# A change to a kernel

A Trainium2 kernel in raw Bass. Each change is traced through the code before it is run; then its result is given, and at the end why.

## The inputs

From the reference program:

~~~python
kernel_name = 'mk_prb_d2_jaxref_r4_2d12f4'
~~~

The reference program's inputs, by name, type and shape:

~~~text
L0_attn_x: float32 [1, 2048, 512]
L0_attn_Wqkv: float32 [512, 1536]
L0_attn_bqkv: float32 [1536]
L0_attn_Wo: float32 [512, 512]
L0_attn_bo: float32 [512]
L0_ffn_Wg: float32 [2, 512]
L0_ffn_W0a: float32 [1024, 512]
L0_ffn_b0a: float32 [1024]
L0_ffn_W0b: float32 [512, 1024]
L0_ffn_b0b: float32 [512]
L0_ffn_W1a: float32 [1024, 512]
L0_ffn_b1a: float32 [1024]
L0_ffn_W1b: float32 [512, 1024]
L0_ffn_b1b: float32 [512]
L1_attn_log_decay: float32 [16]
L1_attn_Wq: float32 [512, 512]
L1_attn_Wk: float32 [512, 512]
L1_attn_Wv: float32 [512, 512]
L1_attn_Wo: float32 [512, 512]
L1_attn_Wg1: float32 [512, 32]
L1_attn_Wg2: float32 [32, 512]
L1_attn_norm_w: float32 [512]
L1_ffn_w1: float32 [1408, 512]
L1_ffn_w2: float32 [1408, 512]
L1_ffn_w3: float32 [512, 1408]
~~~

## The kernel

This version passes the check below. Parts that the changes do not touch are left out, as marked.

~~~python
from contextlib import ExitStack
import numpy as np
import concourse.bass as bass
from concourse import mybir
F32 = mybir.dt.float32
F32R = mybir.dt.float32r
BF16 = mybir.dt.bfloat16
U32, I32 = mybir.dt.uint32, mybir.dt.int32
ALU = mybir.AluOpType
ACT = mybir.ActivationFunctionType
AX = mybir.AxisListType
P = 128
T = 2048
D = 512
KT = D // P
CH = 512
NCH = T // CH
NH = 16
HD = D // NH
HPG = P // HD
TT = CH // P
QT = T // P
NT = QT + 1
FH = 1024
# ... lines 25 to 28 left out
NEG = -1e30
class Stage:
# ... lines 31 to 38 left out
    def sb(self, name, shape, dt=F32):
        return self.stack.enter_context(self.nc.sbuf_tensor(f"{self.name}_{name}", shape, dt))
    def ps(self, name, shape):
        return self.stack.enter_context(self.nc.psum_tensor(f"{self.name}_{name}", shape, F32))
# ... lines 43 to 53 left out
class Chain:
    def __init__(self, eng, sem, base):
        self.eng, self.sem, self.base, self.n = eng, sem, base, 0
    def link(self, ins):
        self.n += 1
        ins.then_inc(self.sem, 1)
        self.eng.wait_ge(self.sem, self.base + self.n)
def wait_alone(pool, sem, value, passed):
    pool.wait_ge(sem, value)
# ... lines 63 to 75 left out
class WeightSplit:
    def __init__(self, st, width, pieces, depth=4, stage=None):
        if stage is None:
            stage = [st.sb(f"wstage{i}", [P, width])[:] for i in range(depth)]
        self.pieces, self.stage, self.depth = pieces, stage, len(stage)
        self.loaded = [st.sem(f"w_loaded{i}") for i in range(self.depth)]
        self.hi_done = st.sem("w_hi_done")
        self.lo_done = st.sem("w_lo_done")
    def load(self, eng, j):
        src, hi, lo = self.pieces[j]
        if j >= self.depth:
            eng.wait_ge(self.lo_done, j - self.depth + 1)
        eng.dma_start(self.stage[j % self.depth][:, 0:src.shape[-1]], src).then_inc(self.loaded[j % self.depth], 16)
    def load_all(self, eng):
        for j in range(len(self.pieces)):
            self.load(eng, j)
    def hi(self, act, j):
        src, hi, lo = self.pieces[j]
        act.wait_ge(self.loaded[j % self.depth], 16 * (j // self.depth + 1))
        act.activation(hi, self.stage[j % self.depth][:, 0:src.shape[-1]], ACT.Copy).then_inc(self.hi_done, 1)
    def hi_by(self, pool, j):
        src, hi, lo = self.pieces[j]
        pool.wait_ge(self.loaded[j % self.depth], 16 * (j // self.depth + 1))
        pool.tensor_copy(hi, self.stage[j % self.depth][:, 0:src.shape[-1]]).then_inc(self.hi_done, 1)
    def hi_all(self, act):
        for j in range(len(self.pieces)):
            self.hi(act, j)
    def lo(self, eng, j):
        src, hi, lo = self.pieces[j]
        eng.wait_ge(self.hi_done, j + 1)
        eng.tensor_tensor(lo, self.stage[j % self.depth][:, 0:src.shape[-1]], hi.bitcast(F32),
                          ALU.subtract).then_inc(self.lo_done, 1)
    def lo_all(self, eng):
        for j in range(len(self.pieces)):
            self.lo(eng, j)
    def wait(self, pe, n=None):
        pe.wait_ge(self.lo_done, len(self.pieces) if n is None else n)
class Quantizer:
    WIDTH = GH // 2
    PIECES = D * GH // P // WIDTH
    def __init__(self, st, weights):
# ... lines 117 to 123 left out
        self.cut, self.made, self.stored = st.sem("q_cut"), st.sem("q_made"), st.sem("q_stored")
    def run(self, pool):
        pieces = [0, 0]
        adds = [0]
        def step(ins):
            ins.then_inc(self.summed, 1)
            adds[0] += 1
            pool.wait_ge(self.summed, adds[0])
        def magnitude(out, x):
            step(pool.tensor_scalar(self.above[:], x, 0.0, 2.0, ALU.max, ALU.mult))
            step(pool.tensor_tensor(out, self.above[:], x, ALU.subtract))
        def add(acc, x):
            step(pool.tensor_tensor(acc, acc, x, ALU.add))
        def fold(buf, n):
            while n > 1:
                add(buf[:, 0:n // 2], buf[:, n - n // 2:n])
# ... lines 140 to 142 left out
        def load(src, k):
            pool.dma_start(self.raw[k % 2][:], pieces_of(src)[k]).then_inc(self.loaded[k % 2], 16)
            pieces[k % 2] += 1
        for j, (w_d, q_d, sums_d) in enumerate(self.weights):
            load(w_d, 0)
            load(w_d, 1)
            for k in range(self.PIECES):
                pool.wait_ge(self.loaded[k % 2], pieces[k % 2] * 16)
                if k == 0:
                    magnitude(self.below[:], self.raw[0][:])
                else:
                    magnitude(self.raw[k % 2][:], self.raw[k % 2][:])
                    add(self.below[:], self.raw[k % 2][:])
                if k + 2 < self.PIECES:
                    load(w_d, k + 2)
            load(w_d, 0)
            load(w_d, 1)
# ... lines 160 to 166 left out
            for i, half in enumerate((0.5, -0.5)):
                pool.tensor_scalar(self.thr[:, i:i + 1], self.total[:, 0:1], 1.0 / (D * GH), 1e-8, ALU.mult, ALU.add
                                   ).then_inc(self.thr_set, 1)
                pool.wait_ge(self.thr_set, 4 * j + 2 * i + 1)
                pool.tensor_scalar(self.thr[:, i:i + 1], self.thr[:, i:i + 1], half, None, ALU.mult
                                   ).then_inc(self.thr_set, 1)
                pool.wait_ge(self.thr_set, 4 * j + 2 * i + 2)
            for k in range(self.PIECES):
                n = j * self.PIECES + k
                pool.wait_ge(self.loaded[k % 2], pieces[k % 2] * 16)
                if n:
                    pool.wait_ge(self.made, n)
# ... lines 179 to 185 left out
                pool.tensor_tensor(self.out[:], self.above[:], self.below[:], ALU.subtract).then_inc(self.made, 1)
                pool.wait_ge(self.made, n + 1)
                pool.dma_start(pieces_of(q_d)[k], self.out[:].bitcast(F32)).then_inc(self.stored, 16)
                if k + 2 < self.PIECES:
                    load(w_d, k + 2)
        pool.wait_ge(self.stored, len(self.weights) * self.PIECES * 16)
def three_passes(pe, out, wh, wl, xh, xl, first, last):
    pe.matmul(out, wh, xh, start=first, stop=False)
    pe.matmul(out, wh, xl, start=False, stop=False)
    return pe.matmul(out, wl, xh, start=False, stop=last)
def rsqrt_newton(dve, chain, out, tmp, root, var, eps):
    chain.link(dve.reciprocal(out, root))
    newton_step(dve, chain, out, tmp, var, eps)
def newton_step(dve, chain, out, tmp, var, eps):
    chain.link(dve.tensor_tensor(tmp, out, out, ALU.mult))
    chain.link(dve.scalar_tensor_tensor(out=tmp, in0=var, scalar=eps, in1=tmp, op0=ALU.add, op1=ALU.mult))
    chain.link(dve.tensor_scalar(tmp, tmp, -0.5, 1.5, ALU.mult, ALU.add))
    chain.link(dve.tensor_tensor(out, out, tmp, ALU.mult))
class TokenNorm:
    LINKS = 5
    def __init__(self, st, x, xh, xl, ident, turned_out, eps, raw=None):
        self.raw = x if raw is None else raw
        self.x, self.xh, self.xl, self.ident, self.out, self.eps = x, xh, xl, ident, turned_out, eps
# ... lines 209 to 213 left out
        self.normed, self.turned = st.sem("ln_normed"), st.sem("ln_turned")
        self.xh_ready, self.xl_ready = st.sem("ln_xh_ready"), st.sem("ln_xl_ready")
    def stats(self, dve, c, arrived):
        for t in range(TT):
            arrived(t)
            if t == 0 and c:
                dve.wait_ge(self.counted, c * TT)
            dve.bn_stats(self.halves[:, t, :], self.raw[c % 2][:, t, :]).then_inc(self.halved, 1)
        for t in range(TT):
            dve.wait_ge(self.halved, c * TT + t + 1)
            dve.bn_aggr(self.mv[c % 2][:, t, :], self.halves[:, t, :]).then_inc(self.counted, 1)
    def take_root(self, act, c):
        act.wait_ge(self.counted, (c + 1) * TT)
        if c:
            act.wait_ge(self.newton, c * self.LINKS)
        act.activation(self.root[:], self.mv[c % 2][:, :, 1], ACT.Sqrt, bias=self.eps[:, 0:1]).then_inc(self.root_ready, 1)
    def normalize(self, dve, c):
        dve.wait_ge(self.root_ready, c + 1)
        if c:
            dve.wait_ge(self.normed, c * TT)
        chain = Chain(dve, self.newton, c * self.LINKS)
        rsqrt_newton(dve, chain, self.inv[:], self.tmp[:], self.root[:], self.mv[c % 2][:, :, 1], LN_EPS)
        assert chain.n == self.LINKS
        for t in range(TT):
            dve.tensor_scalar(self.x[c % 2][:, t, :], self.raw[c % 2][:, t, :], self.mv[c % 2][:, t, 0:1], self.inv[:, t:t + 1],
                              ALU.subtract, ALU.mult).then_inc(self.normed, 1)
    def turn(self, pe, c):
        if c:
            pe.wait_ge(self.xl_ready, c * KT)
# ... lines 243 to 258 stand in the diff
        self.cst = st.sb("cst", [P, 3, P])
        self.ident, self.neg_q = (st.sb(n, [P, P], BF16) for n in ("ident", "neg_q"))
        self.v_stored = st.sem("v_stored")
    @staticmethod
    def operands(t):
        return t[0:KROWS, 1, :].rearrange("p (h t) -> p h t", h=2)
def load_queries(eng, q, p, t, qh_d, ql_d, aq_d, arrived):
    rows = slice(p * 2 * HD, (p + 1) * 2 * HD)
    for b, q_d in enumerate((qh_d, ql_d, qh_d)):
        eng.dma_start(q[b * HD:(b + 1) * HD, :, t].bitcast(F32),
                      q_d[rows, t].rearrange("(h f) t -> f h t", h=2)).then_inc(arrived, 16)
    eng.dma_start(q[QROWS:SROWS, :, t].bitcast(F32),
                  aq_d[p * 8:p * 8 + 8, t].rearrange("(h r) t -> r h t", h=2)).then_inc(arrived, 16)
def load_keys(eng, k, p, t, kh_d, kl_d, ak_d, arrived):
    rows = slice(p * 2 * HD, (p + 1) * 2 * HD)
    for b, k_d in enumerate((kh_d, kh_d, kl_d)):
        eng.dma_start(k[b * HD:(b + 1) * HD, :, t].bitcast(F32),
                      k_d[rows, t].rearrange("(h f) t -> f h t", h=2)).then_inc(arrived, 16)
    eng.dma_start(k[QROWS:KROWS, :, t].bitcast(F32),
                  ak_d[p * 12:p * 12 + 12, t].rearrange("(h r) t -> r h t", h=2)).then_inc(arrived, 16)
LOADS = 4
# ... lines 280 to 294 stand in the diff
        wg, product = st.sb("wg", [P, 2, D]), st.sb("product", [P, D])
        wg_in, wg_ready, gated = st.sem("wg_in"), st.sem("wg_ready"), st.sem("gated")
        full = st.sb("full", [P, 4, CH])
        hi, lo = st.sb("hi", [P, 4, CH], F32R), st.sb("lo", [P, 4, CH], F32R)
        rounded = st.sb("rounded", [P, T], F32R)
        al_in, al_rounded, al_stored = st.sem("al_in"), st.sem("al_rounded"), st.sem("al_stored")
        acc = st.ps("acc", [P, 4, CH])
        turned = st.ps("turned", [P, KT, CH])
        b_in, ident_in, eps_set = st.sem("b_in"), st.sem("ident_in"), st.sem("eps_set")
        first_in = [st.sem(f"first_in{t}") for t in range(TT)]
        x_in = [st.sem(f"x_in{i}") for i in range(2)]
        made, taken = st.sem("made"), st.sem("taken")
        hi_ready, lo_ready = st.sem("hi_ready"), st.sem("lo_ready")
        xn_stored = [st.sem(f"xn_stored{i}") for i in range(2)]
        qk_stored = [st.sem(f"qk_stored{i}") for i in range(4)]
        v_stored = early.v_stored
        norm = TokenNorm(st, x, xh, xl, ident, turned, eps)
        bf_ready, pair_in = st.sem("bf_ready"), st.sem("pair_in")
        block = st.block()
        @block.sync
        def _(sp):
            def load_x(c):
                if c >= 2:
                    sp.wait_ge(norm.turned, (c - 1) * KT)
                    sp.wait_ge(gated, (c - 1) * TT)
                    sp.wait_ge(xn_stored[c % 2], 16)
                sp.dma_start(x[c % 2][:], rows_of(x_d, c)).then_inc(x_in[c % 2], 16)
# ... lines 322 to 327 stand in the diff
            load_x(1)
# ... lines 329 to 337 stand in the diff
                        sp.dma_start(dst[f, c * CH:(c + 1) * CH], src[:, m % 4, :].bitcast(F32)
                                     ).then_inc(qk_stored[m % 4], 16)
                if c == 0:
                    sp.wait_ge(al_stored, len(alibi) * 16)
                sp.wait_ge(qk_stored[0], (c + 1) * 64)
                t = slice(c * CH, (c + 1) * CH)
                load_queries(sp, Early.operands(early.wah), 0, t, qh_d, ql_d, alibi[0][1], pair_in)
                load_keys(sp, Early.operands(early.wbh), 0, t, kh_d, kl_d, alibi[1][1], pair_in)
                sp.wait_ge(taken, (c + 1) * NP)
                sp.dma_start(rows_of(v_d, c), vb[:]).then_inc(v_stored, 16)
            for sem, n in [(xn_stored[i], NCH // 2) for i in range(2)] + [
                    (qk_stored[i], NCH * 2 * NQK // 4) for i in range(4)] + [
                    (pair_in, NCH * 2 * LOADS)]:
                sp.wait_ge(sem, n * 16)
        @block.tensor
        def _(pe):
# ... lines 354 to 378 stand in the diff
            def xn_high(c):
                if c >= 2:
# ... lines 381 to 407 stand in the diff
            def first_tile(t):
                dve.wait_ge(first_in[t], 16)
            def chunk_in(c):
                return lambda t: dve.wait_ge(x_in[c % 2], ((c + 1) // 2) * 16) if t == 0 else None
            def low(n):
# ... lines 413 to 465 stand in the diff
        def _(pool):
            ws.lo_all(pool)
            for j, (src, dst) in enumerate(alibi):
                rows = rounded[0:src.shape[0], :]
                pool.dma_start(rows.bitcast(F32), src).then_inc(al_in, 16)
                pool.wait_ge(al_in, 16 * j + 16)
                pool.tensor_copy(rows, rows.bitcast(F32)).then_inc(al_rounded, 1)
                pool.wait_ge(al_rounded, j + 1)
                pool.dma_start(dst, rows.bitcast(F32)).then_inc(al_stored, 16)
                pool.wait_ge(al_stored, 16 * j + 16)
QROWS, SROWS, KROWS = 3 * HD, 3 * HD + 4, 3 * HD + 6
MAIN = [(c, kt) for c in range(NCH) for kt in range(TT * (c + 1))]
UNITS = [(t, g) for t in range(QT) for g in range(t // TT + 1)]
NS = len(MAIN)
NPAIR = NH // 2
CHUNK_END = [sum(TT * (b + 1) for b in range(c + 1)) for c in range(NCH)]
RANKS_AT, PLACES_AT = NPAIR * NS - QT, NPAIR * NS - TT - 1
LEAD, FIRST_LEAD = 28, 12
MAX_LAG, MOVE_LAG = 1, 1
RING_BANKS, COPY_AT, SECOND_VALUES_AT = 7, 2, 16
def main_span(c, kt):
# ... lines 487 to 505 left out
class ScoreRing:
    def __init__(self):
# ... lines 508 to 516 left out
        for i, product in enumerate(self.order):
            pair = sorted((2 * i % RING_BANKS, (2 * i + 1) % RING_BANKS))
            self.banks[product] = pair
            self.freed[product] = [user.get(b) for b in pair]
            user.update({b: (*product, h) for h, b in enumerate(pair)})
        self.age = {product: i for i, product in enumerate(self.order)}
    def heads(self, product):
        return sorted(range(2), key=lambda h: self.age[self.freed[product][h][:2]] if self.freed[product][h] else -1)
    def score_done(self, g, h):
        return 2 * g + self.heads(("score", g)).index(h) + 1
    def parts(self, ring, product):
        low, high = self.banks[product]
        if high == low + 1:
            return [(slice(0, 2), ring[:, low:high + 1, :])]
        return [(slice(h, h + 1), ring[:, b:b + 1, :]) for h, b in enumerate((low, high))]
class Route:
    def __init__(self, st):
        self.diff = st.sb("diff", [P, QT])
        self.idx, self.take = st.sb("idx", [P, NT], U32), st.sb("take", [P, NT], U32)
        self.f0, self.f1, self.expert = st.sb("f0", [P, NT]), st.sb("f1", [P, NT]), st.sb("expert", [P, NT], I32)
class Router:
    PAD, PARTS, COLS = 16, 5, 3 * NT
    def __init__(self, st, rt, room, lanes, cst_d, out):
        self.rt, self.cst_d, self.out = rt, cst_d, out
        taken = [0]
        def take(n):
            taken[0] += n
            return room[:, taken[0] - n:taken[0]]
        self.cst = take(2 * P + NT + 1 + 2 * QT + P + NT)
        cuts = np.cumsum([0, P, P, NT + 1, QT, QT, P, NT])
        self.tri, self.ones, self.starts, self.token, self.tile, self.lane, self.dump = (
            self.cst[:, int(i):int(j)] for i, j in zip(cuts[:-1], cuts[1:]))
# ... lines 549 to 562 left out
    def load(self, eng):
        eng.dma_start(self.cst, self.cst_d).then_inc(self.cst_in, 16)
    def count(self, dve):
# ... lines 566 to 569 left out
        chain.link(dve.tensor_scalar(self.counts[:, 0, pad:], self.rt.diff[:], 0.0, None, ALU.is_ge))
        for i in range(self.PARTS - 1):
            shift = 2 ** i
            chain.link(dve.tensor_tensor(self.counts[:, i + 1, pad:], self.counts[:, i, pad:],
                                         self.counts[:, i, pad - shift:pad + QT - shift], ALU.add))
# ... lines 575 to 586 left out
    def places(self, dve):
# ... lines 588 to 598 left out
        chain.link(dve.tensor_scalar(rt.f1[:], rt.f0[:], -1.0, 1.0, ALU.mult, ALU.add))
        chain.link(dve.tensor_copy(rt.expert[:], rt.f1[:]))
        chain.link(dve.tensor_reduce(self.base, rt.f0[:], AX.X, ALU.add))
        chain.link(dve.tensor_scalar(self.base, self.base, float(P), None, ALU.mult))
        chain.link(dve.tensor_tensor(self.place, self.token, rank, ALU.subtract))
        chain.link(dve.tensor_scalar(self.place, self.place, self.base, None, ALU.add))
# ... lines 605 to 614 left out
        whole = self.passed[:, :, 0:NT]
        dve.tensor_tensor(tiles, whole, by_tile(self.tile, NT), ALU.mult).then_inc(self.placed, 1)
        dve.tensor_scalar(lanes, whole, self.token[:, 0:1], None, ALU.mult).then_inc(self.placed, 1)
        dve.tensor_copy(ones, whole).then_inc(self.placed, 1)
# ... lines 619 to 635 left out
def attention_stage(nc, early, aq_d, ak_d, qh_d, ql_d, kh_d, kl_d, v_d, att_d, sum_d, rt, route_d, w, ahead, ternary):
    with Stage(nc, "att") as st:
        ident, neg_q, neg_q32, neg_k = early.ident, early.neg_q, early.cst[:, 1, :], early.cst[:, 2, :]
# ... lines 639 to 643 left out
        turned = st.sb("turned", [P, P])
        split = turned[:].rearrange("p (t a h) -> p a h t", t=TT, h=2)[:, 0:2]
        rows = [st.sb(f"rows{i}", [P, TT, HD]) for i in range(2)]
        att = st.sb("att", [P, 2, CH])
        warm = st.sb("warm", [P, 1])
# ... lines 649 to 661 left out
        NG, NN = NPAIR * NS, NPAIR * NCH
        ws = WeightSplit(st, FH, ahead, 2)
# ... lines 664 to 669 left out
        def move_rows(eng, n, heads=(0, 1)):
            p, c = divmod(n, NCH)
            eng.wait_ge(rows_ready, n + 1)
            for h in heads:
                to = qs[p % 2][SROWS:SROWS + 2, h, c * CH:(c + 1) * CH].bitcast(F32).rearrange("a (t b q) -> a t b q", t=TT, q=HD)
                for b in range(P // HD):
                    eng.dma_start(to[:, :, b, :], rows[n % 2][b * HD + h:b * HD + h + 3:2, :, :]).then_inc(row_in[n % 2], 16)
        def moved_at(n):
            made = step_of_unit(min(last_unit_of(n) + (MAX_LAG if last_unit_of(n) >= FIRST_LEAD else 0), NG - 1))
# ... lines 679 to 690 left out
        first, late, whole = slice(0, T - CH), slice(T - CH, T), slice(0, T)
        keys_ahead, keys_behind = slice(0, T // 2), slice(T // 2, T)
        @block.sync
        def _(sp):
            def store(p, c):
                n = p * NCH + c
                sp.wait_ge(copied, n + 1)
                for h in range(2):
                    o, s = (HD, 0) if h == 0 else (2 * HD, 3 * HD)
                    sp.dma_start(att_d[(p * 2 + h) * HD:(p * 2 + h + 1) * HD, c * CH:(c + 1) * CH],
                                 att[o:o + HD, c % 2, :]).then_inc(stored[c % 2], 16)
                    sp.dma_start(sum_d[p * 2 + h:p * 2 + h + 1, c * CH:(c + 1) * CH], att[s:s + 1, c % 2, :]
                                 ).then_inc(stored[c % 2], 16)
            sp.wait_ge(early.v_stored, NCH * 16)
# ... lines 705 to 730 left out
        def _(pe):
            def wait_freed(product, h):
# ... lines 733 to 810 left out
        def _(act):
            def copy_out(p, c):
# ... lines 813 to 816 left out
                act.activation(att[:, c % 2, :], outp[:], ACT.Copy).then_inc(copied, 1)
# ... lines 818 to 837 left out
        def _(dve):
            def over_heads(table, hs):
                return table.rearrange("p (a c) -> p a c", a=1).to_broadcast([P, hs.stop - hs.start, P])
            def take(v):
# ... lines 842 to 844 left out
                if masked_by_vector(v):
                    for hs, banks in rg.parts(ring, ("unit", v)):
                        block = banks[:, :, width - P:width]
                        last = dve.tensor_tensor(block, block, over_heads(neg_q32, hs), ALU.add)
# ... lines 849 to 853 left out
            def mask(g):
                off, _ = main_span(*MAIN[g % NS])
                for i, h in enumerate(rg.heads(("score", g))):
                    block = ring[:, rg.banks["score", g][h], off:off + P]
                    dve.wait_ge(scored, 2 * g + i + 1)
                    dve.tensor_tensor(block, block, neg_k, ALU.add).then_inc(masked, 1)
            def finish_max(n, link):
                c = n % NCH
                if link == 0:
# ... lines 863 to 865 left out
                    ins = dve.tensor_reduce(negmax[:], maxes[:, :, c * TT:(c + 1) * TT, 0:c + 1], AX.X, ALU.max, negate=True)
                else:
                    dve.wait_ge(max_step, n * MAX_LINKS + link)
                if link == 1:
                    ins = dve.tensor_copy(split[:, 0].bitcast(F32R), negmax[:])
                if link == 2:
                    ins = dve.tensor_tensor(split[:, 1].bitcast(F32R), negmax[:], split[:, 0], ALU.subtract)
                if link == 3:
                    if n >= 2:
                        dve.wait_ge(row_in[n % 2], n // 2 * ROW_MOVES)
                    dve.transpose(rows[n % 2][:].rearrange("p t q -> p (t q)"), turned[:]).then_inc(rows_ready, 1)
                else:
                    ins.then_inc(max_step, 1)
            dve.wait_ge(turned_set, 1)
            last_units = {last_unit_of(n): n for n in range(NN)}
            for kind, n in rg.order:
# ... lines 882 to 891 left out
                if (kind, n) == ("score", RANKS_AT - 1):
                    dve.wait_ge(summed, (NPAIR - 1) * NS)
                    dve.wait_ge(ws.lo_done, len(ahead))
# ... lines 895 to 902 left out
        def _(pool):
            pool.memset(turned[:], 0.0).then_inc(turned_set, 1)
            for i in range(2):
                pool.memset(vs[i][:].rearrange("p t (a b) -> p t a b", b=HD)[:, :, 0:4:3, :], 1.0).then_inc(ones_set, 1)
# ... lines 907 to 912 left out
            pool.wait_ge(early.v_stored, NCH * 16)
# ... lines 914 to 919 left out
def attention_constants():
    i, j = np.arange(P)[:, None], np.arange(P)[None, :]
    cst = np.stack([np.eye(P), np.where(j > i, NEG, 0.0), np.where(i > j, NEG, 0.0)], axis=1).astype(np.float32)
    slope = np.float32([1.0 / 2 ** (h / 2) for h in range(NH)])
    hi = (slope.view(np.uint32) & np.uint32(0xFFFFF000)).view(np.float32)
# ... lines 925 to 934 left out
class ExpertWeights:
    def __init__(self, st, early, carried, up_d, down_d, wo_d):
# ... lines 937 to 940 left out
        def pieces(e):
# ... lines 942 to 949 left out
def projection_stage(nc, w, rt, xg, spread_d, xn_d, x_d, att_d, sum_d, out_d):
# ... lines 951 to 954 left out
    with Stage(nc, "proj") as st:
# ... lines 956 to 959 left out
        acc = st.ps("acc", [P, 4, D])
        wide = [st.ps(f"wide{i}", [P, KT, HC]) for i in range(2)]
        ws = WeightSplit(st, FH, w.second, 3)
# ... lines 963 to 965 left out
        hi_ready, lo_ready = st.sem("hi_ready"), st.sem("lo_ready")
        made, added, stored = st.sem("made"), st.sem("added"), w.x1a_stored
# ... lines 968 to 975 left out
        def _(sp):
            def load_att(n):
                if n >= 2:
                    sp.wait_ge(lo_ready, 2 * (n - 1))
# ... lines 980 to 999 left out
        def _(pe):
# ... lines 1001 to 1013 left out
            for n in range(NHC):
                for t in range(PER):
# ... lines 1016 to 1019 left out
                    for k in range(KT):
                        if t == 0 and k % 2 == 0:
                            pe.wait_ge(lo_ready, 2 * n + k // 2 + 1)
                        last = three_passes(pe, acc[:, i % 4, :], ath[n % 2][:, k, s], atl[n % 2][:, k, s],
                                            w.woh[:, k, :], w.wol[:, k, :], k == 0, k == KT - 1)
                    last.then_inc(made, 1)
# ... lines 1026 to 1030 left out
        def _(act):
# ... lines 1032 to 1036 left out
            for n in range(NHC):
                if n >= 2:
                    act.wait_ge(made, (n - 1) * PER)
                for i, ks in enumerate(HALVES):
                    act.wait_ge(scaled, 2 * n + i + 1)
                    act.activation(ath[n % 2][:, ks, :], at[n % 2][:, ks, :], ACT.Copy).then_inc(hi_ready, 1)
# ... lines 1043 to 1047 left out
        def _(dve):
            def scale(n):
                dve.wait_ge(at_in[n % 2], (n // 2 + 1) * 16)
                for i, ks in enumerate(HALVES):
                    dve.wait_ge(widened, 2 * n + i + 1)
                    dve.tensor_tensor(at[n % 2][:, ks, :], at[n % 2][:, ks, :], wide[n % 2][:, ks, :], ALU.mult).then_inc(scaled, 1)
            def low(n):
                for i, ks in enumerate(HALVES):
                    dve.wait_ge(hi_ready, 2 * n + i + 1)
                    dve.tensor_tensor(atl[n % 2][:, ks, :], at[n % 2][:, ks, :], ath[n % 2][:, ks, :].bitcast(F32),
                                      ALU.subtract).then_inc(lo_ready, 1)
            dve.memset(inv[:], 1.0).then_inc(cleared, 1)
            dve.tensor_scalar(rt.take[:], rt.idx[:], float(T - 1), None, ALU.min).then_inc(clamped, 1)
# ... lines 1061 to 1065 left out
            for n in range(NHC):
# ... lines 1067 to 1070 left out
                for t in range(PER):
                    i = n * PER + t
                    dve.wait_ge(made, i + 1)
                    dve.tensor_tensor(y[:, i % 4, :], y[:, i % 4, :], acc[:, i % 4, :], ALU.add).then_inc(added, 1)
# ... lines 1075 to 1084 left out
def experts_stage(nc, w, rt, xg, carried, next_d, ident, ba_d, bb_d, bo_d, xn_d, x1a_d, x1_d):
    HT, WQ_AT = FT // 2, range(2, 2 + 3 * KT, 3)
    with Stage(nc, "moe") as st:
# ... lines 1088 to 1095 left out
        ba_in, b_in, ba_ready, b_ready = (st.sem(n) for n in ("ba_in", "b_in", "ba_ready", "b_ready"))
# ... lines 1097 to 1100 left out
        x_turned, xh_ready, xl_ready = st.sem("x_turned"), st.sem("xh_ready"), st.sem("xl_ready")
# ... lines 1102 to 1107 left out
        def _(sp):
            sp.dma_start(ba[:], ba_d).then_inc(ba_in, 16)
            for dst, src in ((bb, bb_d), (bo, bo_d)):
                sp.dma_start(dst[:], src).then_inc(b_in, 16)
            wq_d, cst_d, ld_f_d = next_d
            sp.dma_start(carried.dist[:], cst_d[:, 0:P]).then_inc(next_in, 16)
            sp.dma_start(carried.ld_f[:], ld_f_d).then_inc(next_in, 16)
# ... lines 1115 to 1120 left out
        def _(pe):
            def expert_cols(weights, e, a):
                return weights[:, bass.ds(e, 1), a:a + CH].rearrange("p a n -> p (a n)")
            def products(out, xh, xl, weights_h, weights_l, e, a, first, last):
                wh, wl = expert_cols(weights_h, e, a), expert_cols(weights_l, e, a)
# ... lines 1126 to 1128 left out
            def x_turn(j):
                if j >= 2:
                    pe.wait_ge(gathered[j % 2], j // 2 * 16)
                if j:
                    pe.wait_ge(xl_ready, j)
# ... lines 1134 to 1136 left out
            def up_half(j, half, e):
                if half == 0:
                    pe.wait_ge(xl_ready, j + 1)
# ... lines 1140 to 1182 left out
        def _(act):
            def x_high(j):
# ... lines 1185 to 1187 left out
                act.activation(xth[j % 2][:], xt[:], ACT.Copy).then_inc(xh_ready, 1)
# ... lines 1189 to 1193 left out
            def h_high(j, half):
# ... lines 1195 to 1197 left out
                act.activation(hth[:, half], ht[:, half], ACT.Copy).then_inc(hh_ready, 1)
# ... lines 1199 to 1203 left out
            for j in range(NT):
# ... lines 1205 to 1211 left out
                if j in WQ_AT:
                    k = WQ_AT.index(j)
                    act.wait_ge(wq_in, (k + 1) * 16)
                    act.activation(carried.h[:, k, :], wq_raw[:], ACT.Copy).then_inc(wq_high, 1)
        @block.vector
        def _(dve):
            def x_low(j):
                dve.wait_ge(xh_ready, j + 1)
                dve.tensor_tensor(xtl[j % 2][:], xt[:], xth[j % 2][:].bitcast(F32), ALU.subtract).then_inc(xl_ready, 1)
            def select(j):
                if j:
                    dve.wait_ge(z_ready, 2 * j)
                dve.scalar_tensor_tensor(out=bsel[:].rearrange("p a n -> p (a n)"), in0=ba[:, 0, :], scalar=rt.f0[:, j:j + 1],
                                         in1=ba[:, 1, :], op0=ALU.mult, op1=ALU.add).then_inc(selected, 1)
            def z_half(j, half):
# ... lines 1227 to 1231 left out
                dve.tensor_tensor(z[:, half, :], up[:, half, :], bsel[:, half, :], ALU.add).then_inc(z_ready, 1)
            def mix(j, half):
                dve.wait_ge(gelued, 2 * j + half + 1)
                dve.wait_ge(relued, 2 * j + half + 1)
                dve.scalar_tensor_tensor(out=g[:, half, :], in0=g[:, half, :], scalar=rt.f0[:, j:j + 1],
                                         in1=r[:, half, :], op0=ALU.mult, op1=ALU.add).then_inc(mixed, 1)
            def h_low(j, half):
                dve.wait_ge(hh_ready, 2 * j + half + 1)
                dve.tensor_tensor(htl[:, half], ht[:, half], hth[:, half].bitcast(F32), ALU.subtract).then_inc(hl_ready, 1)
            def down_bias(j):
                if j:
                    dve.wait_ge(based, j)
                dve.scalar_tensor_tensor(out=bdn[:], in0=bb[:, 0, :], scalar=rt.f0[:, j:j + 1],
                                         in1=bb[:, 1, :], op0=ALU.mult, op1=ALU.add).then_inc(bdn_ready, 1)
            def finish(j):
                dve.wait_ge(downed, j + 1)
                dve.wait_ge(based, j + 1)
                dve.tensor_tensor(y[j % 3][:], y[j % 3][:], down[:, j % 2, :], ALU.add).then_inc(added, 1)
# ... lines 1250 to 1331 left out
class Kept:
    def __init__(self, st):
        self.up = [st.sb(f"up{i}", [P, GT, KT, P], F32R) for i in range(2)]
        self.xh, self.xl = st.sb("xh", [P, KT, CH], F32R), st.sb("xl", [P, KT, CH], F32R)
# ... lines 1336 to 1342 left out
    def load(self, eng, w_d, i, f, arrived):
        eng.dma_start(self.up[i][:, f].bitcast(F32), w_d[i][:, f * P:(f + 1) * P].rearrange("(k p) n -> p k n", p=P)
                      ).then_inc(arrived, 16)
LATE = [(0, GT - 1)] + [(1, f) for f in range(2 * KT, GT)]
GLU_CHUNKS = [NCH - 1] + list(range(NCH - 1))
def glu_stage(nc, kept, w1_d, w2_d, w3_d, xh_d, xl_d, resid_d, out_d):
    LOAD = 3
    with Stage(nc, "glu") as st:
        w1, w2 = kept.up
        w3 = st.sb("w3", [P, GT, D], F32R)
        xh = [kept.xh, st.sb("xh1", [P, KT, CH], F32R)]
        xl = [kept.xl, st.sb("xl1", [P, KT, CH], F32R)]
# ... lines 1355 to 1363 left out
        hi_ready, lo_ready, downed = st.sem("hi_ready"), st.sem("lo_ready"), st.sem("downed")
# ... lines 1365 to 1372 left out
        def load_x(eng, c, par):
            eng.dma_start(xh[par][:].bitcast(F32), tok(feat(xh_d), c)).then_inc(x_in[par], 16)
            eng.dma_start(xl[par][:].bitcast(F32), tok(feat(xl_d), c)).then_inc(x_in[par], 16)
# ... lines 1376 to 1478 left out
class Ring:
# ... lines 1480 to 1493 left out
    def made(self, kind, c, n=0):
        return self.at[kind, c, n] + 1
    def taken(self, kind, c, n=0):
# ... lines 1497 to 1501 left out
def lightning_stage(nc, kept, carried, up_d, cst_d, w_d, wg1_d, wg2_d, decay_p_d, norm_w_d, x_d, zh_d, zl_d, out_d):
    with Stage(nc, "lin") as st:
        NC = 3 * P + HD + KT * P + P + 1
        cst = st.sb("cst", [P, NC])
        at = np.cumsum([0, P, P, P, HD, KT * P, P, 1])
        dist, ld_f = carried.dist[:], carried.ld_f
        causal, cpos, diag, msel, spread, ident, kpos = (cst[:, a:b] for a, b in zip(at[:-1], at[1:]))
        names = ("q", "k", "v", "o")
        wh, wl = {}, {}
# ... lines 1511 to 1518 left out
        eps = st.sb("eps", [P, 1])
# ... lines 1520 to 1523 left out
        xh, xl = kept.xh, kept.xl
# ... lines 1525 to 1537 left out
        pieces = {n: [(w_d[n][k * P:(k + 1) * P, :], wh[n][:, k, :], wl[n][:, k, :]) for k in range(KT)] for n in names}
        pieces["g1"] = [(wg1_d[k * P:(k + 1) * P, :], g1h[:, k, :], g1l[:, k, :]) for k in range(KT)]
        ws = WeightSplit(st, D, [p for n in order for p in pieces[n]],
                         stage=[y[:, t, :] for t in range(TT)] + [
                             kd[:, g].rearrange("p t f -> p (t f)") for g in range(KT)])
        norm = TokenNorm(st, [x, x], [xh, xh], [xl, xl], ident, None, eps)
# ... lines 1544 to 1553 left out
        made, taken = st.sem("made"), {e: st.sem(f"taken_{e}") for e in ("act", "dve")}
        qd_ready = st.sem("qd_ready")
        o_made, updated, fresh_ready, state_ready = (st.sem(n) for n in ("o_made", "updated", "fresh_ready", "state_ready"))
        gated, squared, ms_made = st.sem("gated"), st.sem("squared"), st.sem("ms_made")
        root_ready, newton = st.sem("root_ready"), st.sem("newton")
        normed, hi_ready, lo_ready = st.sem("normed"), st.sem("hi_ready"), st.sem("lo_ready")
# ... lines 1560 to 1563 left out
        def bank(kind, c, n=0):
# ... lines 1565 to 1610 left out
        def _(pe):
# ... lines 1612 to 1639 left out
            def spread_inverses(c):
                pe.wait_ge(newton, (c + 1) * LINKS)
                pe.wait_ge(score_taken, (c + 1) * NI)
                for g in range(KT):
                    rows = slice(g * HD, (g + 1) * HD)
# ... lines 1645 to 1656 left out
            def gates(c):
                wait_taken(pe, "gk", c)
                if c:
                    pe.wait_ge(score_taken, c * NI)
                    pe.wait_ge(normed, c * KT)
                for g in range(KT):
                    rows = slice(g * HD, (g + 1) * HD)
                    last = pe.matmul(wide[:, g, :], g2[rows, :], gk[rows, :], start=True, stop=True)
                last.then_inc(gate_made, 1)
            def scores(c, t):
# ... lines 1667 to 1673 left out
                for g in range(KT):
                    for h in range(HPG):
                        rows = slice(h * HD, (h + 1) * HD)
# ... lines 1677 to 1760 left out
        def _(act):
# ... lines 1762 to 1770 left out
            def take_root(c):
                act.wait_ge(ms_made, c + 1)
                act.activation(root[:], mean_sq[:], ACT.Sqrt, bias=eps[:, 0:1]).then_inc(root_ready, 1)
            def high(c):
                if c:
                    act.wait_ge(made, rg.made("out", c - 1, TT - 1))
                for g in range(KT):
                    act.wait_ge(normed, c * KT + g + 1)
                    act.activation(ogh[g], og[:, g, :], ACT.Copy).then_inc(hi_ready, 1)
# ... lines 1780 to 1784 left out
            def norm_high(c):
                if c:
                    act.wait_ge(z_stored, c * 32)
                for t in range(TT):
                    rows = arrived(act, "norm", c, t).rearrange("p (k n) -> p k n", n=P)
# ... lines 1790 to 1844 left out
        def _(dve):
# ... lines 1846 to 1852 left out
            def normalize(c):
                dve.wait_ge(spread_made, c + 1)
                for g in range(KT):
                    dve.scalar_tensor_tensor(out=og[:, g, :], in0=og[:, g, :], scalar=nw[:, g:g + 1],
                                             in1=wide[:, g, :], op0=ALU.mult, op1=ALU.mult).then_inc(normed, 1)
                for g in range(KT):
                    dve.wait_ge(hi_ready, c * KT + g + 1)
                    dve.tensor_tensor(ogl[:, g, :], og[:, g, :], ogh[g].bitcast(F32),
                                      ALU.subtract).then_inc(lo_ready, 1)
            def first_tile(t):
                dve.wait_ge(first_in[t], 16)
            def chunk_in(c):
                return lambda t: dve.wait_ge(x_in, c * 16) if t == 0 else None
# ... lines 1866 to 1869 left out
                    dve.tensor_tensor(xl[:, :, s], arrived(dve, "norm", c, t).rearrange("p (k n) -> p k n", n=P),
                                      xh[:, :, s].bitcast(F32), ALU.subtract).then_inc(taken["dve"], 1)
            def add_output(c, ts=range(TT)):
# ... lines 1873 to 1876 left out
                to = x if c == NCH - 1 else y
# ... lines 1878 to 1975 left out
def build(nc, i, out):
# ... lines 1977 to 1985 left out
    with Stage(nc, "carried") as cs:
        carried = Carried(cs)
        with Stage(nc, "route") as st:
            rt, early = Route(st), Early(st)
# ... lines 1990 to 2048 left out
~~~

## The check

Each version is built for the chip and then run in the instruction-level simulator with its race detector on. The run must end, and the outputs must be finite and agree with the reference within bounds. A version can fail by a data race, a semaphore race, a deadlock, NaN or inf, wrong values, a read of memory that it has not written, or a refusal by the build. The simulator fills memory that was never written with NaN and refuses most reads of bytes that still belong to an earlier tile. The race detector takes semaphore waits and drains, with what follows from them, as order. Queue order serves between TensorE's matmuls and transposes, except in the row-tile case below; on another engine it does not order a compute instruction's write after an earlier compute instruction's read, whatever the distance. It also counts as data races, when nothing orders them, two engines on one PSUM bank and 32-partition quadrant, reads included; two matmuls from different row tiles of one tiling mode into one bank and quadrant; and two Pool instructions in which different Q7 cores both read or both write the same 16 partitions, the cores being counted from each operand's start partition. A wait on an engine's compute instruction covers its earlier compute instructions. Most reads of SBUF or PSUM bytes last written under another tensor's name are refused, padding included.

## Change 1, to the kernel above

~~~diff
--- before.py
+++ after.py
@@ -243,16 +243,22 @@
         for t in range(TT):
             pe.wait_ge(self.normed, c * TT + t + 1)
             for k in range(KT):
-                ins = pe.transpose(self.out[:, k, t * P:(t + 1) * P], self.x[c % 2][:, t, k * P:(k + 1) * P], self.ident)
-                if t == TT - 1:
+                to = (t, k) if c == 0 else (k, t)
+                ins = pe.transpose(self.out[:, to[0], to[1] * P:(to[1] + 1) * P], self.x[c % 2][:, t, k * P:(k + 1) * P], self.ident)
+                if k == KT - 1 if c == 0 else t == TT - 1:
                     ins.then_inc(self.turned, 1)
-    def high(self, act, c, k):
-        act.wait_ge(self.turned, c * KT + k + 1)
-        act.activation(self.xh[c % 2][:, k, :], self.out[:, k, :], ACT.Copy).then_inc(self.xh_ready, 1)
-    def low(self, dve, c, k):
-        dve.wait_ge(self.xh_ready, c * KT + k + 1)
-        dve.tensor_tensor(self.xl[c % 2][:, k, :], self.out[:, k, :], self.xh[c % 2][:, k, :].bitcast(F32),
-                          ALU.subtract).then_inc(self.xl_ready, 1)
+    @staticmethod
+    def part(t, c, i):
+        return t[:, :, i * P:(i + 1) * P] if c == 0 else t[:, i, :]
+    def rows(self, c, i):
+        return self.out[:, i, :].rearrange("p (k n) -> p k n", n=P) if c == 0 else self.out[:, i, :]
+    def high(self, act, c, i):
+        act.wait_ge(self.turned, c * KT + i + 1)
+        act.activation(self.part(self.xh[c % 2], c, i), self.rows(c, i), ACT.Copy).then_inc(self.xh_ready, 1)
+    def low(self, dve, c, i):
+        dve.wait_ge(self.xh_ready, c * KT + i + 1)
+        dve.tensor_tensor(self.part(self.xl[c % 2], c, i), self.rows(c, i),
+                          self.part(self.xh[c % 2], c, i).bitcast(F32), ALU.subtract).then_inc(self.xl_ready, 1)
 class Early:
     def __init__(self, st):
         self.wah, self.wbh = st.sb("wah", [P, 2, KT * FH], F32R), st.sb("wbh", [P, 2, KT * FH], F32R)
@@ -280,15 +286,16 @@
 def normed_qkv_stage(nc, early, carried, w_d, bqk_d, bv_d, x_d, cst_d, wg_d, diff, xn_d, qh_d, ql_d, kh_d, kl_d, v_d, alibi):
     NQK, NP = 2 * KT, 2 * KT + TT
     STATS_AT, ROOT_AT, NORM_AT, GATES_AT, TURN_AT, HIGH_AT, LOW_AT = 0, 1, 2, 4, 5, 6, 7
+    FIRST = [*range(NQK, NP), *range(NQK)]
+    STATS_FIRST, NORM_FIRST, TURN_FIRST, HIGH_FIRST, LOW_FIRST = 2, 4, 7, 4, 8
     with Stage(nc, "qkv") as st:
         vb = st.sb("vb", [P, TT, D])
         wh, wl = st.sb("wh", [P, KT, 2 * D], F32R), st.sb("wl", [P, KT, 2 * D], F32R)
         thirds = [(slice(j * D, (j + 1) * D), k) for j in range(3) for k in range(KT)]
-        ws = WeightSplit(st, D, [(w_d[k * P:(k + 1) * P, s], wh[:, k, s], wl[:, k, s]) for s, k in thirds[:2 * KT]]
-                         + [(w_d[k * P:(k + 1) * P, s], carried.h[:, k, :], carried.l[:, k, :]) for s, k in thirds[2 * KT:]],
-                         len(thirds))
+        ws = WeightSplit(st, D, [(w_d[k * P:(k + 1) * P, s], carried.h[:, k, :], carried.l[:, k, :]) for s, k in thirds[2 * KT:]]
+                         + [(w_d[k * P:(k + 1) * P, s], wh[:, k, s], wl[:, k, s]) for s, k in thirds[:2 * KT]], len(thirds))
         bqk, bv = st.sb("bqk", [P, NQK]), st.sb("bv", [P, D])
-        ident, eps = early.cst[:, 0, :], st.sb("eps", [P, 1])
+        ident, eps, warm = early.cst[:, 0, :], st.sb("eps", [P, 1]), st.sb("warm", [P, 1])
         x = [st.sb(f"x{i}", [P, TT, D]) for i in range(2)]
         xh, xl = ([t[:, 0, i * KT * CH:(i + 1) * KT * CH].rearrange("p (k t) -> p k t", k=KT) for i in range(2)]
                   for t in (early.wah, early.wbh))
@@ -322,6 +329,8 @@
             for t in range(TT):
                 sp.dma_start(x[0][:, t, :], rows_of(x_d, 0)[:, t, :]).then_inc(first_in[t], 16)
             sp.dma_start(early.cst[:], cst_d).then_inc(ident_in, 16)
+            for j in range(KT, len(ws.pieces)):
+                ws.load(sp, j)
             sp.dma_start(bqk[:], bqk_d).then_inc(b_in, 16)
             sp.dma_start(bv[:], bv_d).then_inc(b_in, 16)
             sp.dma_start(wg[:], wg_d).then_inc(wg_in, 16)
@@ -329,9 +338,9 @@
             for c in range(NCH):
                 sp.wait_ge(norm.normed, (c + 1) * TT)
                 sp.dma_start(rows_of(xn_d, c), x[c % 2][:]).then_inc(xn_stored[c % 2], 16)
-                if c + 2 < NCH:
-                    load_x(c + 2)
                 for m in range(NQK):
+                    if m == KT and c + 2 < NCH:
+                        load_x(c + 2)
                     sp.wait_ge(lo_ready, c * NQK + m + 1)
                     f = slice(m % KT * P, (m % KT + 1) * P)
                     for dst, src in ((qh_d, hi), (ql_d, lo)) if m < KT else ((kh_d, hi), (kl_d, lo)):
@@ -354,25 +363,28 @@
             pe.wait_ge(ident_in, 16)
             norm.turn(pe, 0)
             for c in range(NCH):
-                pe.wait_ge(norm.xl_ready, (c + 1) * KT)
-                for m in range(NP):
-                    n = c * NP + m
-                    if c == 0 and m % KT == 0:
-                        ws.wait(pe, m + KT)
+                if c:
+                    pe.wait_ge(norm.xl_ready, (c + 1) * KT)
+                for i, m in enumerate(FIRST if c == 0 else range(NP)):
+                    n = c * NP + i
+                    if c == 0 and i < TT:
+                        pe.wait_ge(norm.xl_ready, i + 1)
+                    if c == 0 and i % KT == 0:
+                        ws.wait(pe, i + KT)
                     if n >= 4:
                         pe.wait_ge(taken, n - 3)
                     for k in range(KT):
                         edge = (k == 0, k == KT - 1)
                         if m < NQK:
                             s = slice(m * P, (m + 1) * P)
-                            last = three_passes(pe, acc[:, m % 4, :], wh[:, k, s], wl[:, k, s],
+                            last = three_passes(pe, acc[:, i % 4, :], wh[:, k, s], wl[:, k, s],
                                                 xh[c % 2][:, k, :], xl[c % 2][:, k, :], *edge)
                         else:
                             s = slice((m - NQK) * P, (m - NQK + 1) * P)
-                            last = three_passes(pe, acc[:, m % 4, :], xh[c % 2][:, k, s], xl[c % 2][:, k, s],
+                            last = three_passes(pe, acc[:, i % 4, :], xh[c % 2][:, k, s], xl[c % 2][:, k, s],
                                                 carried.h[:, k, :], carried.l[:, k, :], *edge)
                     last.then_inc(made, 1)
-                    if c + 1 < NCH and m == TURN_AT:
+                    if c + 1 < NCH and i == (TURN_AT if c else TURN_FIRST):
                         norm.turn(pe, c + 1)
         @block.scalar
         def _(act):
@@ -381,27 +393,28 @@
                     act.wait_ge(made, (c - 1) * NP)
                 for k in range(KT):
                     norm.high(act, c, k)
-            ws.load_all(act)
             act.wait_ge(eps_set, 1)
-            ws.hi(act, 0)
-            ws.hi(act, 1)
+            act.activation(warm[:], eps[:], ACT.Sqrt)
+            for j in range(KT):
+                ws.load(act, j)
             norm.take_root(act, 0)
-            ws.hi(act, 2)
-            ws.hi(act, 3)
+            for j in range(KT):
+                ws.hi(act, j)
             xn_high(0)
             for j in range(KT, len(ws.pieces)):
                 ws.hi(act, j)
+            norm.take_root(act, 1)
             for c in range(NCH):
                 for m in range(NQK):
                     n = c * NQK + m
-                    act.wait_ge(taken, c * NP + m + 1)
+                    act.wait_ge(taken, c * NP + m + 1 + (0 if c else TT))
                     if n >= 4:
                         act.wait_ge(qk_stored[m % 4], n // 4 * 32)
                     act.activation(hi[:, m % 4, :], full[:, m % 4, :], ACT.Copy).then_inc(hi_ready, 1)
                     if c + 1 < NCH:
-                        if m == ROOT_AT:
+                        if c and m == ROOT_AT:
                             norm.take_root(act, c + 1)
-                        if m == HIGH_AT:
+                        if m == (HIGH_AT if c else HIGH_FIRST):
                             xn_high(c + 1)
         @block.vector
         def _(dve):
@@ -413,53 +426,70 @@
                 dve.wait_ge(hi_ready, n + 1)
                 dve.tensor_tensor(lo[:, n % 4, :], full[:, n % 4, :], hi[:, n % 4, :].bitcast(F32),
                                   ALU.subtract).then_inc(lo_ready, 1)
-            def gates(c):
-                for t in range(TT):
-                    n = c * TT + t
-                    dve.wait_ge(norm.normed, n + 1)
-                    if n:
-                        dve.wait_ge(gated, n)
-                    dve.tensor_tensor_reduce(out=product[:], in0=x[c % 2][:, t, :], in1=wg[:, 0, :], scale=1.0, scalar=0.0,
-                                             op0=ALU.mult, op1=ALU.add, accum_out=diff[:, n:n + 1]).then_inc(gated, 1)
+            def gate(n):
+                c, t = divmod(n, TT)
+                dve.wait_ge(norm.normed, n + 1)
+                if n:
+                    dve.wait_ge(gated, n)
+                dve.tensor_tensor_reduce(out=product[:], in0=x[c % 2][:, t, :], in1=wg[:, 0, :], scale=1.0, scalar=0.0,
+                                         op0=ALU.mult, op1=ALU.add, accum_out=diff[:, n:n + 1]).then_inc(gated, 1)
+            def whole(c, m):
+                n = c * NQK + m
+                if n >= 4:
+                    dve.wait_ge(lo_ready, n - 3)
+                dve.tensor_scalar(full[:, m % 4, :], acc[:, (m if c else m + TT) % 4, :], bqk[:, m:m + 1],
+                                  float(HD) ** -0.5 if m < KT else 1.0, ALU.add, ALU.mult).then_inc(taken, 1)
+                if m:
+                    low(n - 1)
+            def value(c, t):
+                dve.tensor_tensor(vb[:, t, :], acc[:, (NQK + t if c else t) % 4, :], bv[:], ALU.add).then_inc(taken, 1)
             dve.memset(eps[:], LN_EPS).then_inc(eps_set, 1)
             norm.stats(dve, 0, first_tile)
             norm.normalize(dve, 0)
-            for k in range(KT):
-                norm.low(dve, 0, k)
+            for i in range(TT):
+                norm.low(dve, 0, i)
+            dve.wait_ge(wg_in, 16)
+            dve.tensor_tensor(wg[:, 0, :], wg[:, 0, :], wg[:, 1, :], ALU.subtract).then_inc(wg_ready, 1)
+            dve.wait_ge(wg_ready, 1)
+            dve.wait_ge(b_in, 32)
+            for i, m in enumerate(FIRST):
+                dve.wait_ge(made, i + 1)
+                if i < TT:
+                    value(0, i)
+                else:
+                    whole(0, m)
+                if i == STATS_FIRST:
+                    norm.stats(dve, 1, chunk_in(1))
+                if i == NORM_FIRST:
+                    norm.normalize(dve, 1)
+                if i >= LOW_FIRST:
+                    norm.low(dve, 1, i - LOW_FIRST)
+                if i == NP - 1:
+                    low(NQK - 1)
+                if NORM_FIRST < i <= NORM_FIRST + TT:
+                    gate(i - NORM_FIRST - 1)
             dve.wait_ge(ident_in, 16)
             for i, t in enumerate((early.ident, early.neg_q)):
                 dve.tensor_copy(t[:], early.cst[:, i, :]).then_inc(bf_ready, 1)
-            dve.wait_ge(wg_in, 16)
-            dve.tensor_tensor(wg[:, 0, :], wg[:, 0, :], wg[:, 1, :], ALU.subtract).then_inc(wg_ready, 1)
-            dve.wait_ge(wg_ready, 1)
-            gates(0)
-            dve.wait_ge(b_in, 32)
-            for c in range(NCH):
+            for c in range(1, NCH):
                 for m in range(NP):
                     dve.wait_ge(made, c * NP + m + 1)
                     if m < NQK:
-                        n = c * NQK + m
-                        if n >= 4:
-                            dve.wait_ge(lo_ready, n - 3)
-                        dve.tensor_scalar(full[:, m % 4, :], acc[:, m % 4, :], bqk[:, m:m + 1],
-                                          float(HD) ** -0.5 if m < KT else 1.0,
-                                          ALU.add, ALU.mult).then_inc(taken, 1)
-                        if m:
-                            low(n - 1)
+                        whole(c, m)
                     else:
-                        t = m - NQK
-                        if t == 0:
+                        if m == NQK:
                             low(c * NQK + NQK - 1)
-                            if c:
-                                dve.wait_ge(v_stored, c * 16)
-                        dve.tensor_tensor(vb[:, t, :], acc[:, m % 4, :], bv[:], ALU.add).then_inc(taken, 1)
+                            dve.wait_ge(v_stored, c * 16)
+                        value(c, m - NQK)
+                    if c == 1 and 0 < m <= TT:
+                        gate(TT + m - 1)
                     if c + 1 < NCH:
                         if m == STATS_AT:
                             norm.stats(dve, c + 1, chunk_in(c + 1))
                         if m == NORM_AT:
                             norm.normalize(dve, c + 1)
-                        if m == GATES_AT:
-                            gates(c + 1)
+                        if GATES_AT < m <= GATES_AT + TT:
+                            gate((c + 1) * TT + m - GATES_AT - 1)
                         if LOW_AT <= m < LOW_AT + KT:
                             norm.low(dve, c + 1, m - LOW_AT)
         @block.gpsimd
~~~

### Trace

1. The hunks, in the diff's order.
- `TokenNorm`: chunk 0's transposes go to bank t instead of bank k of `turned`. `turned`, `xh_ready` and `xl_ready` then count token tiles. `part` and `rows` choose the matching views.
- Stage head: adds `FIRST` = [8..11, 0..7] and the `*_FIRST` slots, lists the value weights first in `ws`, adds `warm` [P,1].
- sync: loads weight pieces 4 to 11 and moves `load_x(c + 2)` to m = 4.
- tensor: chunk 0 runs in `FIRST` order, acc bank `i % 4`, `turn(1)` after i = 7.
- scalar: a Sqrt into `warm`, four loads, `take_root(1)` before the loop, the chunk 0 `taken` offset, `xn_high(1)` at m = 4.
- vector: `gate`, `whole`, `value`; separate chunk 0 loop; bf16 constant copies move after it.

2. Chunk 0 layout. `turn(0)` at (t, k) writes `out[:, t, k*P:(k+1)*P]`, so bank t holds four feature blocks of token tile t. `rows` views bank i as [P, 4, 128], and `part` gives `xh[0][:, :, i*P:(i+1)*P]`, also [P, 4, 128]. Feature block k lands in `xh[0][:, k, tile i]`, the layout that the matmuls read. The increment falls at k = 3 for each t, so `turned` ends at 4. Is a bank read while PE writes it? `high(0, i)` waits `turned >= i + 1`; PE is then past bank i, and the Trainium skill's PSUM page says matmuls complete in program order. `low` waits `xh_ready >= i + 1`, after ACT has left the bank. `low` has one PSUM input and one SBUF input, which is legal on VectorE.

3. `turn(1)` uses (k, t) and touches all four banks. It waits `xl_ready >= 4`, all of chunk 0's reads, and `normed >= 5..8`. `high(1, k)` waits `turned >= 5 + k`, reached at t = 3. Bank k has no later write there.

4. Weights. The pieces are v in 0..3, q in 4..7, k in 8..11. PE waits `lo_done` 4, 8, 12 at i = 0, 4, 8, and those i use v, q, k. ACT loads 0..3 and SP loads 4..11; the depth is 12, so no load waits for a slot and each slot has its own `loaded` semaphore. ACT's `hi` order is 0..11, matching `hi_done >= j + 1` on Pool.

5. Does a value matmul run before its tokens are split? At i = t PE waits `xl_ready >= t + 1` and reads `s` = tile t only. From i = 4 all four waits have passed, so whole rows of `xh[0]` are ready.

6. acc banks. Chunk 0 writes bank `i % 4`; `value(0, t)` reads bank t, and `whole(0, m)` reads `(m + 4) % 4` with i = m + 4. In later chunks i = m, and the readers use m % 4 and (8 + t) % 4. Reuse waits `taken >= n - 3`; NP = 12 is a multiple of 4, so index n - 4 is the same bank, across chunks too. ACT's wait for `full` in chunk 0 is m + 5, exactly the count after `whole(0, m)`; at c = 1, m = 0 it is 13, also exact.

7. Could the early `take_root(1)` deadlock ACT? It waits `counted >= 8`, from `stats(1)` at DVE i = 2, which needs `made` 3. PE's i = 0..2 need `lo_done` 4 and `xl_ready` 3, both behind ACT work issued earlier (`hi` 0..3, `xn_high(0)`). `stats(1)` also needs `x_in[1]` 16, and `load_x(1)` on SP has no wait. `newton >= 5` comes from `normalize(0)`. DVE at i = 4 finds `made` 5, since ACT finished `hi` 4..7 earlier, then waits `root_ready >= 2`. No cycle.

8. The tightest place is DVE i = 8. `made` 9 needs PE past `turn(1)`, whose `normed` 8 came at DVE i = 4. `whole(0, 4)` waits `lo_ready >= 1`; `low(3)` waits `hi_ready` 4. Then `norm.low(dve, 1, 0)` waits `xh_ready` 5: ACT at m = 4 needs `taken` 9 (just given) and `qk_stored[0] >= 32`, from SP's m = 0, which stands before the moved `load_x(2)`. Next `gate(3)` brings `gated` to 4, which `load_x(2)` waits for. DVE does not wait for SP's m = 4 here, so this advances too.

9. At i = 11: `whole(0, 7)` brings `taken` to 12, `norm.low(1, 3)` finds `xh_ready` 8, and `low(7)` follows ACT's m = 7. ACT's `qk_stored[3] >= 32` comes from m = 3. SP's store of v waits `taken >= 12`. In chunk 1, `value(1, 0)` follows `v_stored >= 16`, so `vb` is not overwritten early.

10. Gates. n = 0..3 at i = 5..8; 4..7 at c = 1, m = 1..4; 8..11 at c = 1, m = 5..8; 12..15 at c = 2, m = 5..8. Each runs once in order, `gated >= n` protecting `product`. `load_x(3)` at SP c = 1, m = 4 waits `gated >= 8`, reached at DVE m = 4, and `turned >= 8`. Its earlier SP wait, `lo_ready` 12, is met by `low(11)` at that same m = 4. The `wg` difference and the wait `b_in >= 32` now stand before the loop, so `wg`, `bqk` and `bv` are covered.

11. Is chunk scratch overwritten while read? `stats(1)` waits `counted >= 4` before reusing `halves`. `normalize(1)` waits `normed >= 4` before `inv` and `tmp`. `root` is guarded by `newton`. `stats(2)` rewrites `mv[0]` after `normalize(1)` already waited `normed >= 4`. `x[0]` is reloaded only behind `turned`, `gated` and `xn_stored[0]`. `xn_high(2)` waits `made >= 12`, covering chunk 0's reads of `xh[0]`, and `xl[0]` follows through `xh_ready`.

12. `full` and `lo`: `whole` at n waits `lo_ready >= n - 3`, and `lo` slot reuse follows `hi_ready`, itself after `qk_stored`. `low(7)` at i = 11 and `low(8c + 7)` at m = 8 keep `lo_ready` consecutive.

13. Semaphore races: at `load_x(2)` only chunk 0's store has raised `xn_stored[0]`; the chunk 2 store comes later on SP. `x_in[0]` 16 is `load_x(2)` alone.

14. New operands: `warm` reads `eps` after `eps_set`; nothing reads `warm`, and it grows SBUF by a few bytes per partition. The moved bf16 copies still wait `ident_in`; no printed wait uses `bf_ready` inside this stage.

15. Forecast: no fault has been found. The riskiest new access is chunk 0's by-tile use of `turned` and `xh[0]`, closed by `pe.wait_ge(norm.xl_ready, i + 1)` and `act.wait_ge(self.turned, c * KT + i + 1)`. The version should pass.

Verdict before the run: it passes the check (chance of passing: 88 in 100).

### Result

The version passed the check. It also gave the right result on a Trainium2 chip.

## Why change 1 passed

A near version failed with a data race:

~~~text
PsumBankConflict: PSUM bank conflict (core 0): Activation READ(qkv_turned) and the earlier PE WRITE(qkv_turned) both use PSUM bank 4, partitions 0-31, and nothing orders them: the earlier instruction is PE instruction #9 and engine Activation is only synchronized with PE instructions through #4.
Prior Instruction I-247 :  PE Matmult wait:S[qkv_ln_normed]>=3 out=[dt.float32@qkv_turned_set+256:[[2048, 128], [1, 128]]] in=[dt.float32@route_cst_set:[[384, 128], [1, 128]], dt.float32@qkv_x0_set+1024:[[2048, 128], [1, 128]]] start_tensor_calc=True stop_tensor_calc=True is_transpose=True tile_size=(128, 128) tile_position=(0, 0) 
[cut]
~~~

From that version to this one:

~~~diff
--- before.py
+++ after.py
@@ -244,5 +244,6 @@
             pe.wait_ge(self.normed, c * TT + t + 1)
             for k in range(KT):
-                ins = pe.transpose(self.out[:, k, t * P:(t + 1) * P], self.x[c % 2][:, t, k * P:(k + 1) * P], self.ident)
+                to = (t, k) if c == 0 else (k, t)
+                ins = pe.transpose(self.out[:, to[0], to[1] * P:(to[1] + 1) * P], self.x[c % 2][:, t, k * P:(k + 1) * P], self.ident)
                 if k == KT - 1 if c == 0 else t == TT - 1:
                     ins.then_inc(self.turned, 1)
@@ -250,10 +251,12 @@
     def part(t, c, i):
         return t[:, :, i * P:(i + 1) * P] if c == 0 else t[:, i, :]
+    def rows(self, c, i):
+        return self.out[:, i, :].rearrange("p (k n) -> p k n", n=P) if c == 0 else self.out[:, i, :]
     def high(self, act, c, i):
         act.wait_ge(self.turned, c * KT + i + 1)
-        act.activation(self.part(self.xh[c % 2], c, i), self.part(self.out, c, i), ACT.Copy).then_inc(self.xh_ready, 1)
+        act.activation(self.part(self.xh[c % 2], c, i), self.rows(c, i), ACT.Copy).then_inc(self.xh_ready, 1)
     def low(self, dve, c, i):
         dve.wait_ge(self.xh_ready, c * KT + i + 1)
-        dve.tensor_tensor(self.part(self.xl[c % 2], c, i), self.part(self.out, c, i),
+        dve.tensor_tensor(self.part(self.xl[c % 2], c, i), self.rows(c, i),
                           self.part(self.xh[c % 2], c, i).bitcast(F32), ALU.subtract).then_inc(self.xl_ready, 1)
 class Early:
@@ -336,7 +339,7 @@
                 sp.wait_ge(norm.normed, (c + 1) * TT)
                 sp.dma_start(rows_of(xn_d, c), x[c % 2][:]).then_inc(xn_stored[c % 2], 16)
-                if c + 2 < NCH:
-                    load_x(c + 2)
                 for m in range(NQK):
+                    if m == KT and c + 2 < NCH:
+                        load_x(c + 2)
                     sp.wait_ge(lo_ready, c * NQK + m + 1)
                     f = slice(m % KT * P, (m % KT + 1) * P)
~~~

The change counts chunk 0's `turned` by token tile, so ACT may start after one tile. With PE running on to the next tile without waiting for the readers, that is safe only if a tile's four transposes own a whole bank. `to = (t, k) if c == 0 else (k, t)` provides this: tile t fills bank t of `turned`, the increment falls at k = 3, and `high(0, i)`, waiting `turned >= i + 1`, reads only bank i through `rows`. PE is then done with that bank until `turn(1)`, which waits `xl_ready >= 4`.

The near version counted by tile but wrote `self.out[:, k, t * P:(t + 1) * P]` and read `self.part(self.out, c, i)`, a slice across all four banks. Its message fits: PE #9, waiting `normed >= 3`, writes `turned+256`, which is tile t = 2, k = 0, in the first bank of `turned` (bank 4). Activation is ordered only through #4, tile 0's last transpose. The columns are disjoint; the bank is shared. The last hunk of that diff concerns another fault, which the message does not report: with `load_x(2)` ahead of the m loop, SP would wait `gated >= 4` before its m = 0 stores, while `gate(3)` stands behind `norm.low(dve, 1, 0)`, which by step 8 needs those stores.

The deciding rule is in the check, the message and the skill's PSUM page: two engines may not use one bank and 32-partition quadrant unordered, whatever the columns. The page says the hardware does not arbitrate and reports collisions as errors with wrong reads, so the near version would likely be harmful on a chip (not run).

The trace in hindsight. Step 2 decided the case: it placed tile t in bank t, put the increment at k = 3, and asked whether PE still writes a bank being read. The near version's message confirms that this was the right question.

Recounted: step 6's `m + 5` and 13, step 8's `made` 9 and `gated` 4, and step 10's gate slots all agree with the code. The pass settles for the simulator the no-cycle claims of steps 7 to 9 and the reuse claims of steps 11 to 13; the chip run gave the right result. Step 14 limits its `bf_ready` remark to printed waits, and nothing in the verdict hangs on it. Step 15 names the riskiest access correctly.

To carry over. When a semaphore that released a PSUM result by one index is changed to release it by another, check that the units released early lie in banks the producer has finished writing, not merely in different columns of a bank it still writes.
